# A change to a kernel

A Trainium2 kernel in raw Bass for eight cores. Each change is traced through the code before it is run; then its result is given, and at the end why.

## The inputs

From the reference program:

~~~python
kernel_name = 'mk_seq_postln_d1_jaxref_2048_e02376'
def setup_inputs(seed: int = 0):
    np.random.seed(seed)
    _w = jnp.asarray
    def _L0_attn_setup():
        import jax, jax.numpy as jnp
        import numpy as np
        D_MODEL = 2048
        NUM_HEADS = 16
        HEAD_DIM = D_MODEL // NUM_HEADS
        LAYER_IDX = 0
        NUM_LAYERS = 13
        REINIT_LAMBDA = 0.8
        def _heads(t, B, S):
            return t.reshape(B, S, NUM_HEADS, HEAD_DIM).transpose(0, 2, 1, 3)
        key = jax.random.key(seed)
        ks = jax.random.split(key, 8)
        B, S = (2, 2048)
        x = jax.random.normal(ks[0], (B, S, D_MODEL), dtype=jnp.float32)
        init = 1.0 / np.sqrt(D_MODEL)
        def w(k):
            return jax.random.uniform(k, (D_MODEL, D_MODEL), dtype=jnp.float32, minval=-init, maxval=init)
        lam_init = REINIT_LAMBDA * ((LAYER_IDX + 1) / NUM_LAYERS)
        return {'x': x, 'q1_w': w(ks[1]), 'k1_w': w(ks[2]), 'q2_w': w(ks[3]), 'k2_w': w(ks[4]), 'v_w': w(ks[5]), 'o_w': w(ks[6]), 'lambda_param': jnp.full((NUM_HEADS,), lam_init, dtype=jnp.float32)}
    _L0_attn_in = _L0_attn_setup()
    def _L0_ffn_setup():
        import jax, jax.numpy as jnp
        import numpy as np
        EPS = 1e-07
        def per_token_quant_int8(x, eps=EPS):
            absmax = jnp.max(jnp.abs(x), axis=-1, keepdims=True)
            scale = jnp.maximum(absmax, eps) / 127.0
            q = jnp.clip(jnp.round(x / scale), -128, 127).astype(jnp.int8)
            return (q, scale)
        key = jax.random.key(seed)
        k1, k2, k3, k4 = jax.random.split(key, 4)
        B, S, IN, OUT = (4, 4096, 2048, 2048)
        x = jax.random.normal(k1, (B, S, IN), dtype=jnp.float32)
        weight = jax.random.randint(k2, (OUT, IN), -127, 128, dtype=jnp.int32).astype(jnp.int8)
        w_scale = jax.random.uniform(k3, (OUT, 1), dtype=jnp.float32) * 0.01 + 0.0001
        bias = jax.random.normal(k4, (OUT,), dtype=jnp.float32)
        return {'x': x, 'weight': weight, 'w_scale': w_scale, 'bias': bias}
    _L0_ffn_in = _L0_ffn_setup()
    _d = {
        "L0_attn_x": _L0_attn_in["x"],
        "L0_attn_q1_w": _L0_attn_in["q1_w"],
        "L0_attn_k1_w": _L0_attn_in["k1_w"],
        "L0_attn_q2_w": _L0_attn_in["q2_w"],
        "L0_attn_k2_w": _L0_attn_in["k2_w"],
        "L0_attn_v_w": _L0_attn_in["v_w"],
        "L0_attn_o_w": _L0_attn_in["o_w"],
        "L0_attn_lambda_param": _L0_attn_in["lambda_param"],
        "L0_ffn_weight": _L0_ffn_in["weight"],
        "L0_ffn_w_scale": _L0_ffn_in["w_scale"],
        "L0_ffn_bias": _L0_ffn_in["bias"],
    }
    _x0 = _d["L0_attn_x"]
    _d["L0_attn_x"] = jax.random.normal(jax.random.fold_in(jax.random.key(seed), 1), (8, 2048, 2048), dtype=_x0.dtype)
    del _x0
    return _d
~~~

## The kernel

This version passes the check below. Parts that the changes do not touch are left out, as marked.

~~~python
from contextlib import ExitStack
import numpy as np
import concourse.bass as bass
import concourse.mybir as mybir
from concourse.bass_utils import run_bass_kernel_spmd
F32 = mybir.dt.float32
BF16 = mybir.dt.bfloat16
F16 = mybir.dt.float16
I8 = mybir.dt.int8
AX = mybir.AxisListType.X
OP = mybir.AluOpType
AF = mybir.ActivationFunctionType
D = 2048
S = 2048
H = 16
NC_ = 16
NT = 16
NB = 4
NM = 5
GPH = NB * NM
NSTEP = H * NT
WSLOTS = 7
PVLAG = 8
NPC = 4
PCH = NC_ // NPC
NPRE = 3
HC = H - 1
FILL = (0, 8, 8, 8, 3, 12, 12, 12, 3, 8, 12, 12, 3, 12, 12, 12)
TB_MAJOR = (0, H - 1)
INV_SQRT_HD = 1.0 / np.sqrt(128.0)
MAGIC = 12582912.0
LN_EPS = 1e-5
Q_EPS = 1e-7
INV_D = 1.0 / 2048.0
INV127 = 1.0 / 127.0
def group_of(h, grp):
    if h in TB_MAJOR:
        return grp // NM, grp % NM
    return grp % NB, grp // NB
def group_at(h, tb, m):
    return GPH * h + (tb * NM + m if h in TB_MAJOR else m * NB + tb)
def fill_units():
    units, g = [], 0
    for i in range(NPRE):
        for qr in range(4):
            units.append([(i, qr, g, c) for c in range(HC if i == 0 else H)])
            g += 1
    head = units[0][:12] + units[1][:12] + units[0][12:] + units[1][12:]
    return head + [u for grp in units[2:] for u in grp]
FUNITS = fill_units()
NFG = 4 * NPRE
FREST = sum(FILL)
FMID = (FREST + len(FUNITS)) // 2
def first_moment(i):
    if i <= NPRE:
        return i + 1
    return 6 if i == NPRE + 1 else 2 * i - 1
def first_col(i):
    return 4 if 1 <= i < NPRE else 0
def last_moment(i):
    if i < 2:
        return 5 + 2 * i
    return min(2 * i + 4, i + NT + 1)
def fill_span(qt):
    return sum(FILL[:qt]), sum(FILL[:qt + 1])
def fill_groups(lo, hi):
    return [u[2] for u in FUNITS[lo:hi] if u[3] == (HC if u[0] == 0 else H) - 1]
def build_program():
    nc = bass.Bass("TRN2", target_bir_lowering=False)
    xt_d = nc.dram_tensor("xT", [NB, 128, NC_ * 512], F32, kind="ExternalInput").ap()
    x_d = nc.dram_tensor("x", [NT, 4, 128, 512], F32, kind="ExternalInput").ap()
    w_d = nc.dram_tensor("wqkv", [H * NM, NPC, 128, PCH * 128], F32, kind="ExternalInput").ap()
    wo_d = nc.dram_tensor("wo", [NC_, 4, 128, 512], F32, kind="ExternalInput").ap()
    wf_d = nc.dram_tensor("wffn", [NC_, 4, 128, 512], I8, kind="ExternalInput").ap()
    wob_d = nc.dram_tensor("wob", [NC_, 4, 128, 512], BF16).ap()
    wsb_d = nc.dram_tensor("wsb", [128, D], F32, kind="ExternalInput").ap()
    bb_d = nc.dram_tensor("bb", [128, D], F32, kind="ExternalInput").ap()
    lam_d = nc.dram_tensor("lam", [128, H], F32, kind="ExternalInput").ap()
    out_d = nc.dram_tensor("out", [S, D], F32, kind="ExternalOutput").ap()
    osc_d = nc.dram_tensor("osc", [NT, HC, 128, 128], BF16).ap()
    with ExitStack() as top:
        E = top.enter_context
        def sems(*names):
            return [E(nc.semaphore(n)) for n in names]
# ... lines 85 to 87 left out
        sPJ, sEV, sS, sEXP, sST, sD, sPV, sOE, sVT = sems(
            "sPJ", "sEV", "sS", "sEXP", "sST", "sD", "sPV", "sOE", "sVT")
# ... lines 90 to 95 left out
        sOC = [sOC0, sOC1]
        sPU, sPX, sOF0, sOF1 = sems("sPU", "sPX", "sOF0", "sOF1")
        sOF = [sOF0, sOF1]
        sXI = sems("sXI0", "sXI1", "sXI2", "sXI3")
        sXJ = sems("sXJ0", "sXJ1", "sXJ2", "sXJ3")
        sOS = sems("sOS0", "sOS1", "sOS2", "sOS3")
        sTQ = sems("sTQ0", "sTQ1")
        sA, sF, sZ, sSQ, sQ, sZ2, sVC, sNF, sNL, sRN, sGC, sFE = sems(
            "sA", "sF", "sZ", "sSQ", "sQ", "sZ2", "sVC", "sNF", "sNL", "sRN", "sGC", "sFE")
        scale_all = E(nc.sbuf_tensor("scale_all", [128, NT], F32))
        o15 = E(nc.sbuf_tensor("o15", [128, S], BF16))
        xw = E(nc.sbuf_tensor("xw", [128, NC_ * S], BF16))
        psS = [E(nc.psum_tensor("psS0", [128, 1024], F32)), E(nc.psum_tensor("psS1", [128, 1024], F32))]
        psP = E(nc.psum_tensor("psP", [128, 1024], F32))
        psO = E(nc.psum_tensor("psO", [128, 1024], F32))
        blk = E(nc.Block())
        with ExitStack() as pc:
            C = pc.enter_context
            xr = [C(nc.sbuf_tensor(f"xr{i}", [128, D], F32)) for i in range(2)]
            oc = C(nc.sbuf_tensor("oc", [128, 2 * HC * 128], BF16))
            xr.append(C(nc.sbuf_tensor("xr2", [128, D], F32)))
            wf = C(nc.sbuf_tensor("wf", [128, NC_ * D], BF16))
            xr.append(C(nc.sbuf_tensor("xr3", [128, D], F32)))
            wsb = C(nc.sbuf_tensor("wsb_sb", [128, D], F32))
            bb = C(nc.sbuf_tensor("bb_sb", [128, D], F32))
            qb = C(nc.sbuf_tensor("qb", [128, D], BF16))
            tf = C(nc.sbuf_tensor("tf", [128, 1024], F32))
            qt_ = [C(nc.sbuf_tensor("qT0", [128, NC_, 128], BF16))]
            f16 = C(nc.sbuf_tensor("f16", [128, 1024], F16))
            qt_.append(C(nc.sbuf_tensor("qT1", [128, NC_, 128], BF16)))
            dump = C(nc.sbuf_tensor("dump", [128, 1024], BF16))
            st = C(nc.sbuf_tensor("st", [128, 16], F32))
            stp = C(nc.sbuf_tensor("stp", [128, 4 * NPRE], F32))
            mv = C(nc.sbuf_tensor("mv", [128, 4], F32))
            lv = C(nc.sbuf_tensor("lv", [128, 16], F32))
        with ExitStack() as pa:
            A = pa.enter_context
            wr = A(nc.sbuf_tensor("wr", [128, WSLOTS * 2048], BF16))
            qk = [A(nc.sbuf_tensor("qk0", [128, 4 * S], BF16))]
            vt = A(nc.sbuf_tensor("vt", [128, 2 * S], BF16))
            vv = [A(nc.sbuf_tensor("vv0", [128, NT, 128], BF16))]
            p1 = A(nc.sbuf_tensor("p1", [128, 4 * S], BF16))
            p2 = A(nc.sbuf_tensor("p2", [128, 3 * S], BF16))
            dt = [A(nc.sbuf_tensor("dt0", [128, NT, 512], BF16)), A(nc.sbuf_tensor("dt1", [128, NT, 512], BF16))]
            qk.append(A(nc.sbuf_tensor("qk1", [128, 4 * S], BF16)))
            vv.append(A(nc.sbuf_tensor("vv1", [128, NT, 128], BF16)))
            ot = A(nc.sbuf_tensor("ot", [128, 1024], BF16))
            lam_sb = A(nc.sbuf_tensor("lam_sb", [128, H], F32))
            neglam = A(nc.sbuf_tensor("neglam", [128, H], F32))
            acc = A(nc.sbuf_tensor("acc", [128, 16], F32))
            ss = A(nc.sbuf_tensor("ss", [128, 4], F32))
            rr = A(nc.sbuf_tensor("rr", [128, 4], F32))
            gg = A(nc.sbuf_tensor("gg", [128, 2], F32))
            def add_fill(ve, g):
                i, qr = g // 4, g % 4
                ve.wait_ge(sPU, g + 1)
                if qr == 0:
                    ve.wait_ge(sXI[i], 16)
                z = xr[i][:, qr * 512:(qr + 1) * 512]
                ve.scalar_tensor_tensor(z, psP[:, (g % 2) * 512:(g % 2) * 512 + 512], 1.0, z, OP.mult, OP.add,
                                        accum_out=stp[:, g:g + 1]).then_inc(sPX, 1)
            banks = [psP[:, 0:512], psP[:, 512:1024], psO[:, 0:512], psO[:, 512:1024],
                     psS[0][:, 0:512], psS[0][:, 512:1024], psS[1][:, 0:512], psS[1][:, 512:1024]]
            def vturned(h):
                return 16 * (NB + h)
            def wcount(i):
                return 16 * (i // WSLOTS + (0 if i % WSLOTS < NM else 1))
            def dest(h, tb, m):
                if m == 0:
                    return vt[:, (h % 2) * S + tb * 512:(h % 2) * S + (tb + 1) * 512]
                return qk[h % 2][:, (m - 1) * S + tb * 512:(m - 1) * S + (tb + 1) * 512]
            @blk.gpsimd
            def _(g):
                def wload(i):
                    g.dma_start(
                        out=wr[:, (i % WSLOTS) * 2048:(i % WSLOTS + 1) * 2048].rearrange("p (q t) -> p q t", q=NPC),
                        in_=w_d[i].rearrange("q p t -> p q t")).then_inc(sW[i % WSLOTS], 16)
                def xpiece(tb, p):
                    w = PCH * 512
                    g.dma_start(out=xw[:, tb * 8192 + p * w:tb * 8192 + (p + 1) * w],
                                in_=xt_d[tb][:, p * w:(p + 1) * w]).then_inc(sX[tb][p], 16)
                def wpiece(i, p):
                    w = PCH * 128
                    g.dma_start(out=wr[:, i * 2048 + p * w:i * 2048 + (p + 1) * w],
                                in_=w_d[i, p]).then_inc(sX[0][p], 16)
                for n in range(NB * NPC):
                    tb, p = n // NPC, n % NPC
                    if tb >= 1:
                        ob, op = (n - 3) // NPC, (n - 3) % NPC
                        g.wait_ge(sX[ob][op], 16 * (NM + 1) if ob == 0 else 16)
                    xpiece(tb, p)
                    if tb == 0:
                        for i in range(NM):
                            wpiece(i, p)
                wload(5)
                wload(6)
                for i in range(WSLOTS, H * NM):
                    old = i - WSLOTS
                    freed = group_at(old // NM, NB - 1, old % NM) + 1
                    g.wait_ge(sPJ, max(freed, GPH + 2 * old) if old < 2 * WSLOTS else freed)
                    if wcount(i) > 16:
                        g.wait_ge(sW[i % WSLOTS], wcount(i) - 16)
                    wload(i)
                    if i % 4 == 0 and i >= 16:
                        g.dma_start(out=wob_d[i // 4 - 4], in_=wo_d[i // 4 - 4]).then_inc(sWC, 16)
            @blk.sync
            def _(sy):
                sy.dma_start(out=lam_sb[:], in_=lam_d).then_inc(sLAM, 16)
                def vtrans(h, tb, n):
                    sy.wait_ge(sEV, group_at(h, tb + n - 1, 0) + 1)
                    if tb == 0:
                        if h >= 2:
                            sy.wait_ge(sPV, NB * (h - 1))
                        if h >= 1:
                            sy.wait_ge(sVT, vturned(h - 1))
                    sy.dma_start_transpose(out=vv[h % 2][:, 4 * tb:4 * (tb + n), :],
                                           in_=vt[:, (h % 2) * S + tb * 512:(h % 2) * S + (tb + n) * 512]
                                           ).then_inc(sVT, 16)
                def dtrans(s):
                    b, j = s // 4, s % 4
                    sy.wait_ge(sD, s + 1)
                    if b >= 1:
                        sy.wait_ge(sDT[j], 16 * b)
                    if b >= 2:
                        sy.wait_ge(sPV, b - 1)
                    sy.dma_start_transpose(
                        out=dt[b % 2][:, :, j * 128:(j + 1) * 128],
                        in_=p1[:, j * S:(j + 1) * S]).then_inc(sDT[j], 16)
                def owrite(b):
                    h, qb = b // 4, b % 4
                    sy.wait_ge(sOE, b + 1)
                    if b >= 2:
                        sy.wait_ge(sOW[b % 2], 16 * (b // 2))
                    sy.dma_start(
                        out=osc_d[qb * 4:qb * 4 + 4, h].rearrange("j p t -> p j t"),
                        in_=ot[:, (b % 2) * 512:(b % 2) * 512 + 512].rearrange("p (j t) -> p j t", j=4),
                    ).then_inc(sOW[b % 2], 16)
                def vstep(h):
                    return max((group_at(h, NB - 1, 0) - GPH * h + 1) * NC_ // 20, PVLAG - 3)
                for tb in range(NB):
                    vtrans(0, tb, 1)
                for s in range(NSTEP):
                    dtrans(s)
                    if s // NT + 1 < H and s % NT == vstep(s // NT + 1):
                        vtrans(s // NT + 1, 0, NB)
                    if s % 4 == 3 and s >= PVLAG + 1 and (s - PVLAG - 1) // 4 < NB * HC:
                        owrite((s - PVLAG - 1) // 4)
            @blk.tensor
            def _(te):
                def proj_first(tb, p, m):
                    g = tb * NM + m
                    if m == 0:
                        if tb == 0 and p == 0:
                            te.wait_ge(sX[0][1], 16 * (NM + 1))
                        te.wait_ge(sX[tb][p], 16 * (NM + 1) if tb == 0 else 16)
                    if p == 0 and g >= 8:
                        te.wait_ge(sEV, g - 7)
# ... lines 253 to 256 left out
                    if p == NPC - 1:
                        mm.then_inc(sPJ, 1)
                def proj(h, u):
                    grp, c = u // NC_, u % NC_
# ... lines 261 to 273 left out
                def score(s, j):
# ... lines 275 to 282 left out
                    for n in range(2):
                        k0 = (2 * a + 1) * S + half * 1024 + n * 512
                        mm = te.matmul(psS[k % 2][:, n * 512:(n + 1) * 512], q,
                                       qk[h % 2][:, k0:k0 + 512], start=True, stop=True)
                    mm.then_inc(sS, 1)
                def pv(b, kt):
                    h = b // 4
                    if kt == 0:
                        for j in range(4):
                            te.wait_ge(sDT[j], 16 * (b + 1))
                        te.wait_ge(sVT, vturned(h))
                        if b >= 2:
                            te.wait_ge(sOE, b - 1)
# ... lines 296 to 298 left out
                    if kt == NT - 1:
                        mm.then_inc(sPV, 1)
                for tb in range(NB):
                    for p in range(NPC):
                        for m in range(NM):
                            proj_first(tb, p, m)
                def fill(n):
                    i, qr, g, c = FUNITS[n]
                    if c == 0:
                        if g % 4 == 0:
                            te.wait_ge(sOF[i % 2], 16 * (i // 2 + 1))
                        te.wait_ge(sEV, GPH * H)
                        if g >= 2:
                            te.wait_ge(sPX, g - 1)
                    if g == 0 and c % 4 == 0:
                        te.wait_ge(sWO[c // 4], 64)
                    if c == HC:
                        te.wait_ge(sOE, NB * HC + 1)
                        lhs = o15[:, i * 128:(i + 1) * 128]
                    else:
                        lhs = oc[:, (i % 2) * HC * 128 + c * 128:(i % 2) * HC * 128 + (c + 1) * 128]
                    last = c == (HC if i == 0 else H) - 1
                    mm = te.matmul(psP[:, (g % 2) * 512:(g % 2) * 512 + 512], lhs,
                                   xw[:, c * D + qr * 512:c * D + (qr + 1) * 512], start=(c == 0), stop=last)
# ... lines 323 to 342 left out
                for half in range(2):
                    te.wait_ge(sEXP, 4 * NSTEP - 1 + half)
                    te.wait_ge(sOE, NB * HC + 1)
                    for n in range(2):
                        mm = te.matmul(psS[half][:, n * 512:(n + 1) * 512], o15[:, 0:128],
                                       xw[:, HC * D + half * 1024 + n * 512:HC * D + half * 1024 + (n + 1) * 512],
                                       start=True, stop=True)
                    mm.then_inc(sA, 1)
                for u in range(FMID, len(FUNITS)):
                    fill(u)
# ... lines 353 to 355 left out
            def _(sc):
                def oevac(b):
                    sc.wait_ge(sPV, b + 1)
                    if 2 <= b < NB * HC:
                        sc.wait_ge(sOW[b % 2], 16 * (b // 2))
                    sc.copy(ot[:, (b % 2) * 512:(b % 2) * 512 + 512] if b < NB * HC
                            else o15[:, (b % NB) * 512:(b % NB) * 512 + 512],
                            psO[:, (b % 2) * 512:(b % 2) * 512 + 512]).then_inc(sOE, 1)
                for s in range(NSTEP):
                    for j in range(4):
                        k = 4 * s + j
                        a, half = j // 2, j % 2
                        if j == 0 and s >= 4:
                            sc.wait_ge(sDT[s % 4], 16 * (s // 4))
                        if j == 2 and s >= 3:
                            sc.wait_ge(sD, s - 2)
                        sc.wait_ge(sS, k + 1)
                        base = (s % 4) * S if a == 0 else (s % 3) * S
                        out = (p1 if a == 0 else p2)[:, base + half * 1024:base + half * 1024 + 1024]
                        sc.activation(out, psS[k % 2][:], AF.Exp, scale=INV_SQRT_HD,
                                      accum_out=acc[:, (s % 4) * 4 + j:(s % 4) * 4 + j + 1]).then_inc(sEXP, 1)
                        if j == 1 and s >= PVLAG + 1 and (s - PVLAG - 1) % 4 == 0:
                            oevac((s - PVLAG - 1) // 4)
            @blk.vector
            def _(ve):
                def evac(g):
# ... lines 382 to 384 left out
                    if tb == 0 and m == 0 and h >= 2:
                        ve.wait_ge(sVT, vturned(h - 2))
                    src = banks[g % 8] if h == 0 else psP[:, (g % 2) * 512:(g % 2) * 512 + 512]
                    ve.tensor_copy(dest(h, tb, m), src).then_inc(sEV, 1)
                def combine(s):
                    h, r = s // NT, s % 2
                    a4 = (s % 4) * 4
                    pa_, pb_ = p1[:, (s % 4) * S:(s % 4 + 1) * S], p2[:, (s % 3) * S:(s % 3 + 1) * S]
                    ve.wait_ge(sEXP, 4 * s + 4)
                    ve.tensor_tensor(ss[:, 2 * r:2 * r + 2], acc[:, a4:a4 + 4:2], acc[:, a4 + 1:a4 + 4:2],
                                     OP.add).then_inc(sST, 1)
                    ve.wait_ge(sST, 4 * s + 1)
                    ve.reciprocal(rr[:, 2 * r:2 * r + 2], ss[:, 2 * r:2 * r + 2]).then_inc(sST, 1)
                    ve.wait_ge(sST, 4 * s + 2)
                    ve.tensor_scalar(gg[:, r:r + 1], rr[:, 2 * r + 1:2 * r + 2], neglam[:, h:h + 1], None,
                                     OP.mult).then_inc(sST, 1)
                    ve.tensor_scalar(pa_, pa_, rr[:, 2 * r:2 * r + 1], None, OP.mult).then_inc(sST, 1)
                    ve.wait_ge(sST, 4 * s + 4)
                    ve.scalar_tensor_tensor(pa_, pb_, gg[:, r:r + 1], pa_, OP.mult, OP.add).then_inc(sD, 1)
                ve.wait_ge(sLAM, 16)
                ve.tensor_scalar(neglam[:], lam_sb[:], -1.0, None, OP.mult)
# ... lines 406 to 417 left out
                combine(NSTEP - 1)
                for g in fill_groups(FREST, FMID):
                    add_fill(ve, g)
        psA = psS
        psF = [[psP, psO], psS]
        @blk.gpsimd
        def _(g):
            def woload(c):
                g.wait_ge(sPJ, group_at(H - 1, c // 4, NM - 1) + 1)
                g.dma_start(out=xw[:, c * D:(c + 1) * D].rearrange("p (q t) -> p q t", q=4),
                            in_=wob_d[c].rearrange("q p t -> p q t")).then_inc(sWO[c // 4], 16)
            def ocfirst(i):
                b = NB * (HC - 1) + i // 4
                g.wait_ge(sOW[b % 2], 16 * (b // 2 + 1))
                if i >= 2:
                    g.wait_ge(sPU, 4 * (i - 1))
                    g.wait_ge(sOF[i % 2], 16 * (i // 2))
                g.dma_start(
                    out=oc[:, (i % 2) * HC * 128:(i % 2 + 1) * HC * 128].rearrange("p (h t) -> p h t", h=HC),
                    in_=osc_d[i].rearrange("h p t -> p h t")).then_inc(sOF[i % 2], 16)
            def xload(i):
                g.dma_start(out=xr[i % 4][:].rearrange("p (q t) -> p q t", q=4),
                            in_=x_d[i].rearrange("q p t -> p q t")).then_inc(sXI[i % 4], 16)
            def wfload(c):
                g.dma_start(out=wf[:, c * D:(c + 1) * D].rearrange("p (q t) -> p q t", q=4),
                            in_=wf_d[c].rearrange("q p t -> p q t")).then_inc(sWF[c // 4], 16)
            def at_step(qt):
                g.wait_ge(sS, 4 * (NT * HC + qt))
            g.wait_ge(sWC, 16 * NC_)
            for c in range(8):
                woload(c)
            ocfirst(0)
            for c in range(8, NC_):
                woload(c)
            xload(0)
            at_step(4)
            ocfirst(1)
            xload(1)
            ocfirst(2)
            at_step(8)
            xload(2)
            g.wait_ge(sVT, 16 * (NB + H - 1))
            g.wait_ge(sPV, NB * HC)
            for c in range(6):
                at_step(9 + c)
                wfload(c)
            ocfirst(3)
            g.wait_ge(sPV, NB * H - 1)
            for c in range(14, 16):
                wfload(c)
            g.wait_ge(sD, NSTEP)
            for c in range(11, 14):
                wfload(c)
            gn = [0]
            def tick(inst):
                gn[0] += 1
                inst.then_inc(sGC, 1)
                g.wait_ge(sGC, gn[0])
            def moments(n, scol, col):
                g.wait_ge(sSQ, 2 * n)
                m, e = mv[:, 0:1], mv[:, 1:2]
                var, r0, t = (lv[:, col + j:col + j + 1] for j in range(3))
                r, nb = lv[:, col + 4:col + 5], lv[:, col + 5:col + 6]
                tick(g.tensor_tensor(mv[:, 2:4], st[:, scol:scol + 2], st[:, scol + 2:scol + 4], OP.add))
                tick(g.tensor_scalar(mv[:, 0:2], mv[:, 2:4], INV_D, None, OP.mult))
                tick(g.tensor_tensor(t, m, m, OP.mult))
                tick(g.tensor_tensor(t, e, t, OP.subtract))
                tick(g.tensor_scalar(var, t, LN_EPS, None, OP.add))
                tick(g.tensor_tensor(r0, var, lv[:, 15:16], OP.pow))
                tick(g.tensor_tensor(t, r0, r0, OP.mult))
                tick(g.tensor_tensor(t, t, var, OP.mult))
                tick(g.tensor_scalar(t, t, -0.5, 1.5, OP.mult, OP.add))
                tick(g.tensor_tensor(r, r0, t, OP.mult))
                tick(g.tensor_tensor(t, m, r, OP.mult))
                g.tensor_scalar(nb, t, -1.0, None, OP.mult).then_inc(sRN, 1)
            def first(i):
                if 1 <= i < NPRE:
                    g.wait_ge(sPX, 4 * i + 4)
                    tick(g.tensor_tensor(st[:, 4:8:2], stp[:, 4 * i:4 * i + 2], stp[:, 4 * i + 2:4 * i + 4], OP.add))
                moments(first_moment(i), first_col(i), 0)
            tick(g.memset(lv[:, 15:16], -0.5))
            first(0)
            for j in range(4):
# ... lines 501 to 503 left out
            first(1)
            first(2)
            first(3)
            for i in range(NT):
                moments(last_moment(i), 8 + 4 * (i % 2), 8)
                if i == 0:
                    first(4)
                if 2 <= i < NT - 3:
                    first(i + 3)
        @blk.sync
        def _(sy):
            def ocload(i):
                if i == 4:
                    sy.wait_ge(sPU, NFG)
                else:
                    sy.wait_ge(sA, 2 * (i - 3))
                if i >= 6:
                    sy.wait_ge(sOC[i % 2], 16 * (i // 2 - 2))
                sy.dma_start(
                    out=oc[:, (i % 2) * HC * 128:(i % 2 + 1) * HC * 128].rearrange("p (h t) -> p h t", h=HC),
                    in_=osc_d[i].rearrange("h p t -> p h t")).then_inc(sOC[i % 2], 16)
            def qtrans(i):
                sy.wait_ge(sQ, 2 * (i + 1))
                if i >= 2:
                    sy.wait_ge(sF, 2 * (i - 1))
                    sy.wait_ge(sTQ[i % 2], 16 * (i // 2))
                sy.dma_start_transpose(out=qt_[i % 2][:], in_=qb[:]).then_inc(sTQ[i % 2], 16)
            def xload(i):
                sy.wait_ge(sOS[i % 4], 32 * (i // 4))
                sy.dma_start(out=xr[i % 4][:].rearrange("p (q t) -> p q t", q=4),
                             in_=x_d[i].rearrange("q p t -> p q t")).then_inc(sXJ[i % 4], 16)
            def store(i):
                for half in range(2):
                    sy.wait_ge(sNL, 2 * i + half + 1)
                    sy.dma_start(out=out_d[i * 128:(i + 1) * 128, half * 1024:(half + 1) * 1024],
                                 in_=xr[i % 4][:, half * 1024:(half + 1) * 1024]).then_inc(sOS[i % 4], 16)
            sy.wait_ge(sOW[0], 16 * NB * HC // 2)
            sy.wait_ge(sOW[1], 16 * NB * HC // 2)
            ocload(4)
            sy.wait_ge(sPV, NB * H)
            sy.dma_start(out=xr[3][:].rearrange("p (q t) -> p q t", q=4),
                         in_=x_d[3].rearrange("q p t -> p q t")).then_inc(sXJ[3], 16)
# ... lines 546 to 560 left out
        def _(te):
            def outproj(i):
                if i == NPRE:
                    te.wait_ge(sOF[i % 2], 16 * (i // 2 + 1))
                else:
                    te.wait_ge(sOC[i % 2], 16 * (i // 2 - 1))
                te.wait_ge(sOE, NB * HC + 1 + i // 4)
                for half in range(2):
                    te.wait_ge(sZ, 2 * (i - NPRE) + half + 1)
                    for c in range(NC_):
                        lhs = (o15[:, i * 128:(i + 1) * 128] if c == HC else
                               oc[:, (i % 2) * HC * 128 + c * 128:(i % 2) * HC * 128 + (c + 1) * 128])
                        for n in range(2):
                            mm = te.matmul(
                                psA[half][:, n * 512:(n + 1) * 512], lhs,
                                xw[:, c * D + half * 1024 + n * 512:c * D + half * 1024 + (n + 1) * 512],
                                start=(c == 0), stop=(c == NC_ - 1))
                    mm.then_inc(sA, 1)
            def ffn(i):
                te.wait_ge(sTQ[i % 2], 16 * (i // 2 + 1))
                for half in range(2):
                    if i == 0:
                        te.wait_ge(sPX, NFG)
                        te.wait_ge(sOE, NB * H)
                    elif i == NT - 2:
                        te.wait_ge(sZ, 2 * (NT - NPRE + 1))
                    elif i == NT - 1:
                        te.wait_ge(sFE, 2 * (i - 2) + half + 1)
                    else:
                        te.wait_ge(sFE, 2 * (i - 1) + half + 1)
                    for c in range(NC_):
                        if i == 0 and half == 0 and c % 4 == 0:
                            te.wait_ge(sWF[c // 4], 64)
                        for n in range(2):
                            mm = te.matmul(
                                psF[i == NT - 2][half][:, n * 512:(n + 1) * 512],
                                qt_[i % 2][:, c, :],
                                wf[:, c * D + half * 1024 + n * 512:c * D + half * 1024 + (n + 1) * 512],
                                start=(c == 0), stop=(c == NC_ - 1))
                    mm.then_inc(sF, 1)
            outproj(NPRE)
            for i in range(NT):
                ffn(i)
                if i == 0:
                    outproj(NPRE + 1)
                if i >= 2 and i + NPRE < NT:
                    outproj(i + NPRE)
        @blk.scalar
        def _(sc):
            nsq = [0]
            def squares(i, half, col):
                nsq[0] += 1
                if nsq[0] >= 2:
                    sc.wait_ge(sSQ, nsq[0] - 1)
                sc.activation(dump[:], xr[i % 4][:, half * 1024:(half + 1) * 1024], AF.Square,
                              accum_out=st[:, col + 2 * half + 1:col + 2 * half + 2]).then_inc(sSQ, 1)
            def normalise(i, n, col, sem):
                sc.wait_ge(sRN, n)
                for half in range(2):
                    y = xr[i % 4][:, half * 1024:(half + 1) * 1024]
                    sc.activation(y, y, AF.Identity, scale=lv[:, col + 4:col + 5],
                                  bias=lv[:, col + 5:col + 6]).then_inc(sem, 1)
            def first_norm(i):
                for half in range(2):
                    if 1 <= i < NPRE:
                        sc.wait_ge(sPX, 4 * i + 2 * half + 2)
                    else:
                        sc.wait_ge(sZ, 2 * (i if i == 0 else i - NPRE + 1) + half + 1)
                    squares(i, half, first_col(i))
                normalise(i, first_moment(i), 0, sNF)
            def last_norm(i):
                for half in range(2):
                    sc.wait_ge(sZ2, 2 * i + half + 1)
                    squares(i, half, 8 + 4 * (i % 2))
                normalise(i, last_moment(i), 8, sNL)
            first_norm(0)
            for b in range(NB * H - 2, NB * H):
                sc.wait_ge(sPV, b + 1)
                sc.copy(o15[:, (b % NB) * 512:(b % NB + 1) * 512],
                        psO[:, (b % 2) * 512:(b % 2 + 1) * 512]).then_inc(sOE, 1)
            first_norm(1)
            first_norm(2)
            first_norm(3)
            for i in range(NT):
                last_norm(i)
                if i == 0:
                    first_norm(4)
                if 2 <= i < NT - 3:
                    first_norm(i + 3)
        @blk.vector
        def _(ve):
            vn = [0]
            def tick(inst):
                vn[0] += 1
                inst.then_inc(sVC, 1)
            def fence():
                ve.wait_ge(sVC, vn[0])
            def add_x(i, half):
                k = 2 * (i if i == 0 else i - NPRE + 1) + half
                ve.wait_ge(sA, k + 1)
                if half == 0:
                    if i == 0:
                        ve.wait_ge(sPX, 4)
                    elif i == NPRE:
                        ve.wait_ge(sXJ[i], 16)
                    else:
                        ve.wait_ge(sXJ[i % 4], 16 * (i // 4 + (1 if i % 4 == NPRE else 0)))
                z = xr[i % 4][:, half * 1024:(half + 1) * 1024]
                ve.scalar_tensor_tensor(z, psA[half][:], 1.0, z, OP.mult, OP.add,
                                        accum_out=st[:, 2 * half:2 * half + 1]).then_inc(sZ, 1)
            def quantise(i):
                y = xr[i % 4][:]
                am, inv = lv[:, 6:7], lv[:, 7:8]
                ve.wait_ge(sNF, 2 * i + 2)
                tick(ve.tensor_reduce(am, y, AX, OP.max, apply_absolute_value=True))
                fence()
                tick(ve.tensor_scalar(scale_all[:, i:i + 1], am, Q_EPS, INV127, OP.max, OP.mult))
                fence()
                tick(ve.reciprocal(inv, scale_all[:, i:i + 1]))
                fence()
                if i >= 1:
                    ve.wait_ge(sTQ[(i - 1) % 2], 16 * ((i - 1) // 2 + 1))
                for half in range(2):
                    hs = slice(half * 1024, (half + 1) * 1024)
                    tick(ve.tensor_scalar(tf[:], xr[i % 4][:, hs], inv, MAGIC, OP.mult, OP.add))
                    fence()
                    ve.tensor_scalar(qb[:, hs], tf[:], MAGIC, None, OP.subtract).then_inc(sQ, 1)
                    ve.wait_ge(sQ, 2 * i + half + 1)
            def add_ffn(i, half):
                hs = slice(half * 1024, (half + 1) * 1024)
                z = xr[i % 4][:, hs]
                c = 8 + 4 * (i % 2) + 2 * half
                if i >= 2:
                    ve.wait_ge(sNL, 2 * (i - 1))
                ve.wait_ge(sF, 2 * i + half + 1)
                ve.scalar_tensor_tensor(tf[:], psF[i == NT - 2][half][:], scale_all[:, i:i + 1], wsb[:, hs],
                                        OP.mult, OP.mult).then_inc(sFE, 1)
                ve.wait_ge(sFE, 2 * i + half + 1)
                tick(ve.tensor_tensor(f16[:], tf[:], bb[:, hs], OP.add))
                fence()
                ve.scalar_tensor_tensor(z, f16[:], 1.0, z, OP.mult, OP.add,
                                        accum_out=st[:, c:c + 1]).then_inc(sZ2, 1)
                ve.wait_ge(sZ2, 2 * i + half + 1)
            add_x(0, 0)
            add_x(0, 1)
# ... lines 706 to 713 left out
            for i in range(NT):
                if i == NT - 3:
                    quantise(NT - 1)
                add_ffn(i, 0)
                add_ffn(i, 1)
                if i < 2:
                    quantise(i + 3)
                if 3 <= i < NT - 3:
                    quantise(i + 2)
# ... lines 723 to 725 left out
                if 2 <= i < NT - 3:
                    add_x(i + 3, 0)
                    add_x(i + 3, 1)
    return nc
_NC_CACHE = None
def kernel(L0_attn_x, L0_attn_q1_w, L0_attn_k1_w, L0_attn_q2_w, L0_attn_k2_w,
           L0_attn_v_w, L0_attn_o_w, L0_attn_lambda_param,
           L0_ffn_weight, L0_ffn_w_scale, L0_ffn_bias):
    global _NC_CACHE
    B = L0_attn_x.shape[0]
    def head_major(w):
        wt = np.ascontiguousarray(np.asarray(w).T)
        return wt.reshape(16, 128, 16, 128).transpose(2, 1, 0, 3)
    parts = [head_major(w) for w in (L0_attn_v_w, L0_attn_q1_w, L0_attn_k1_w,
                                     L0_attn_q2_w, L0_attn_k2_w)]
    wqkv = np.stack(parts, axis=1).reshape(16 * 5, 128, 4, 4 * 128)
    wqkv = np.ascontiguousarray(wqkv.transpose(0, 2, 1, 3))
    def quarters(a):
        return np.ascontiguousarray(a.reshape(16, 128, 4, 512).transpose(0, 2, 1, 3))
    wo = quarters(np.asarray(L0_attn_o_w).T)
    wffn = quarters(np.asarray(L0_ffn_weight).T)
    wsb = np.ascontiguousarray(np.broadcast_to(
        np.asarray(L0_ffn_w_scale)[:, 0][None, :], (128, 2048)))
    bb = np.ascontiguousarray(np.broadcast_to(
        np.asarray(L0_ffn_bias)[None, :], (128, 2048)))
    lam = np.ascontiguousarray(np.broadcast_to(
        np.asarray(L0_attn_lambda_param)[None, :], (128, 16)))
    if _NC_CACHE is None:
        _NC_CACHE = build_program()
    nc = _NC_CACHE
    in_maps = []
    for b in range(B):
        xb = np.ascontiguousarray(np.asarray(L0_attn_x[b]))
        xt = xb.T.reshape(16, 128, 4, 512).transpose(2, 1, 0, 3)
        in_maps.append({
            "xT": np.ascontiguousarray(xt).reshape(4, 128, 16 * 512),
            "x": quarters(xb),
            "wqkv": wqkv, "wo": wo, "wffn": wffn,
            "wsb": wsb, "bb": bb, "lam": lam,
        })
    res = run_bass_kernel_spmd(nc, in_maps, core_ids=list(range(8)))
    out = np.stack([np.asarray(r["out"]) for r in res.results], axis=0)
    return out.astype(np.float32)
~~~

## The check

Each version is built for the chip and then run in the instruction-level simulator with its race detector on. The run must end, and the outputs must be finite and agree with the reference within bounds. A version can fail by a data race, a semaphore race, a deadlock, NaN or inf, wrong values, a read of memory that it has not written, or a refusal by the build. The simulator fills memory that was never written with NaN and refuses most reads of bytes that still belong to an earlier tile.

## Change 1, to the kernel above

~~~diff
--- before.py
+++ after.py
@@ -25,7 +25,7 @@
 PCH = NC_ // NPC
 NPRE = 3
 HC = H - 1
-FILL = (0, 8, 8, 8, 3, 12, 12, 12, 3, 8, 12, 12, 3, 12, 12, 12)
+FILL = (3, 12, 9, 0, 3, 12, 12, 12, 3, 12, 12, 12, 3, 12, 12, 12)
 TB_MAJOR = (0, H - 1)
 INV_SQRT_HD = 1.0 / np.sqrt(128.0)
 MAGIC = 12582912.0
@@ -45,8 +45,9 @@
         for qr in range(4):
             units.append([(i, qr, g, c) for c in range(HC if i == 0 else H)])
             g += 1
-    head = units[0][:12] + units[1][:12] + units[0][12:] + units[1][12:]
-    return head + [u for grp in units[2:] for u in grp]
+    for a, b, n in ((0, 1, 12), (4, 5, HC)):
+        units[a], units[b] = units[a][:n] + units[b][:n], units[a][n:] + units[b][n:]
+    return [u for grp in units for u in grp]
 FUNITS = fill_units()
 NFG = 4 * NPRE
 FREST = sum(FILL)
@@ -77,7 +78,7 @@
     bb_d = nc.dram_tensor("bb", [128, D], F32, kind="ExternalInput").ap()
     lam_d = nc.dram_tensor("lam", [128, H], F32, kind="ExternalInput").ap()
     out_d = nc.dram_tensor("out", [S, D], F32, kind="ExternalOutput").ap()
-    osc_d = nc.dram_tensor("osc", [NT, HC, 128, 128], BF16).ap()
+    osc_d = nc.dram_tensor("osc", [NT, 128, HC * 128], BF16).ap()
     with ExitStack() as top:
         E = top.enter_context
         def sems(*names):
@@ -100,8 +101,8 @@
         sXJ = sems("sXJ0", "sXJ1", "sXJ2", "sXJ3")
         sOS = sems("sOS0", "sOS1", "sOS2", "sOS3")
         sTQ = sems("sTQ0", "sTQ1")
-        sA, sF, sZ, sSQ, sQ, sZ2, sVC, sNF, sNL, sRN, sGC, sFE = sems(
-            "sA", "sF", "sZ", "sSQ", "sQ", "sZ2", "sVC", "sNF", "sNL", "sRN", "sGC", "sFE")
+        sA, sF, sZ, sSQ, sQ, sZ2, sVC, sNF, sNL, sNE, sVAR, sSD, sRN, sGC, sFE = sems(
+            "sA", "sF", "sZ", "sSQ", "sQ", "sZ2", "sVC", "sNF", "sNL", "sNE", "sVAR", "sSD", "sRN", "sGC", "sFE")
         scale_all = E(nc.sbuf_tensor("scale_all", [128, NT], F32))
         o15 = E(nc.sbuf_tensor("o15", [128, S], BF16))
         xw = E(nc.sbuf_tensor("xw", [128, NC_ * S], BF16))
@@ -111,10 +112,17 @@
         blk = E(nc.Block())
         with ExitStack() as pc:
             C = pc.enter_context
-            xr = [C(nc.sbuf_tensor(f"xr{i}", [128, D], F32)) for i in range(2)]
-            oc = C(nc.sbuf_tensor("oc", [128, 2 * HC * 128], BF16))
-            xr.append(C(nc.sbuf_tensor("xr2", [128, D], F32)))
-            wf = C(nc.sbuf_tensor("wf", [128, NC_ * D], BF16))
+            xr1 = C(nc.sbuf_tensor("xr1", [128, D], F32))
+            oc1 = C(nc.sbuf_tensor("oc1", [128, HC * 128], BF16))
+            st = C(nc.sbuf_tensor("st", [128, 16], F32))
+            stp = C(nc.sbuf_tensor("stp", [128, 4 * NPRE], F32))
+            mv = C(nc.sbuf_tensor("mv", [128, 4], F32))
+            lv = C(nc.sbuf_tensor("lv", [128, 16], F32))
+            xr0 = C(nc.sbuf_tensor("xr0", [128, D], F32))
+            xr = [xr0, xr1, C(nc.sbuf_tensor("xr2", [128, D], F32))]
+            wfa = C(nc.sbuf_tensor("wfa", [128, 4 * D], BF16))
+            oc = [C(nc.sbuf_tensor("oc0", [128, HC * 128], BF16)), oc1]
+            wfb = C(nc.sbuf_tensor("wfb", [128, (NC_ - 4) * D], BF16))
             xr.append(C(nc.sbuf_tensor("xr3", [128, D], F32)))
             wsb = C(nc.sbuf_tensor("wsb_sb", [128, D], F32))
             bb = C(nc.sbuf_tensor("bb_sb", [128, D], F32))
@@ -124,10 +132,6 @@
             f16 = C(nc.sbuf_tensor("f16", [128, 1024], F16))
             qt_.append(C(nc.sbuf_tensor("qT1", [128, NC_, 128], BF16)))
             dump = C(nc.sbuf_tensor("dump", [128, 1024], BF16))
-            st = C(nc.sbuf_tensor("st", [128, 16], F32))
-            stp = C(nc.sbuf_tensor("stp", [128, 4 * NPRE], F32))
-            mv = C(nc.sbuf_tensor("mv", [128, 4], F32))
-            lv = C(nc.sbuf_tensor("lv", [128, 16], F32))
         with ExitStack() as pa:
             A = pa.enter_context
             wr = A(nc.sbuf_tensor("wr", [128, WSLOTS * 2048], BF16))
@@ -160,6 +164,8 @@
                 return 16 * (NB + h)
             def wcount(i):
                 return 16 * (i // WSLOTS + (0 if i % WSLOTS < NM else 1))
+            def wf_at(c, lo, hi):
+                return wfa[:, c * D + lo:c * D + hi] if c < 4 else wfb[:, (c - 4) * D + lo:(c - 4) * D + hi]
             def dest(h, tb, m):
                 if m == 0:
                     return vt[:, (h % 2) * S + tb * 512:(h % 2) * S + (tb + 1) * 512]
@@ -227,7 +233,7 @@
                     if b >= 2:
                         sy.wait_ge(sOW[b % 2], 16 * (b // 2))
                     sy.dma_start(
-                        out=osc_d[qb * 4:qb * 4 + 4, h].rearrange("j p t -> p j t"),
+                        out=osc_d[qb * 4:qb * 4 + 4, :, h * 128:(h + 1) * 128].rearrange("j p t -> p j t"),
                         in_=ot[:, (b % 2) * 512:(b % 2) * 512 + 512].rearrange("p (j t) -> p j t", j=4),
                     ).then_inc(sOW[b % 2], 16)
                 def vstep(h):
@@ -316,7 +322,7 @@
                         te.wait_ge(sOE, NB * HC + 1)
                         lhs = o15[:, i * 128:(i + 1) * 128]
                     else:
-                        lhs = oc[:, (i % 2) * HC * 128 + c * 128:(i % 2) * HC * 128 + (c + 1) * 128]
+                        lhs = oc[i % 2][:, c * 128:(c + 1) * 128]
                     last = c == (HC if i == 0 else H) - 1
                     mm = te.matmul(psP[:, (g % 2) * 512:(g % 2) * 512 + 512], lhs,
                                    xw[:, c * D + qr * 512:c * D + (qr + 1) * 512], start=(c == 0), stop=last)
@@ -418,6 +424,28 @@
                 combine(NSTEP - 1)
                 for g in fill_groups(FREST, FMID):
                     add_fill(ve, g)
+        def moments(e, tick, n, scol, col, late=0):
+            e.wait_ge(sSQ, 2 * n)
+            m, x2 = mv[:, 0:1], mv[:, 1:2]
+            var, r0, t = (lv[:, col + j:col + j + 1] for j in range(3))
+            r, nb = lv[:, col + 4:col + 5], lv[:, col + 5:col + 6]
+            tick(e.tensor_tensor(mv[:, 2:4], st[:, scol:scol + 2], st[:, scol + 2:scol + 4], OP.add))
+            tick(e.tensor_scalar(mv[:, 0:2], mv[:, 2:4], INV_D, None, OP.mult))
+            tick(e.tensor_tensor(t, m, m, OP.mult))
+            tick(e.tensor_tensor(t, x2, t, OP.subtract))
+            if late:
+                e.tensor_scalar(var, t, LN_EPS, None, OP.add).then_inc(sVAR, 1)
+                e.wait_ge(sSD, late)
+                tick(e.reciprocal(r0, lv[:, col + 3:col + 4]))
+            else:
+                tick(e.tensor_scalar(var, t, LN_EPS, None, OP.add))
+                tick(e.tensor_tensor(r0, var, lv[:, 15:16], OP.pow))
+            tick(e.tensor_tensor(t, r0, r0, OP.mult))
+            tick(e.tensor_tensor(t, t, var, OP.mult))
+            tick(e.tensor_scalar(t, t, -0.5, 1.5, OP.mult, OP.add))
+            tick(e.tensor_tensor(r, r0, t, OP.mult))
+            tick(e.tensor_tensor(t, m, r, OP.mult))
+            e.tensor_scalar(nb, t, -1.0, None, OP.mult).then_inc(sRN, 1)
         psA = psS
         psF = [[psP, psO], psS]
         @blk.gpsimd
@@ -432,36 +460,49 @@
                 if i >= 2:
                     g.wait_ge(sPU, 4 * (i - 1))
                     g.wait_ge(sOF[i % 2], 16 * (i // 2))
-                g.dma_start(
-                    out=oc[:, (i % 2) * HC * 128:(i % 2 + 1) * HC * 128].rearrange("p (h t) -> p h t", h=HC),
-                    in_=osc_d[i].rearrange("h p t -> p h t")).then_inc(sOF[i % 2], 16)
+                g.dma_start(out=oc[i % 2][:], in_=osc_d[i]).then_inc(sOF[i % 2], 16)
             def xload(i):
                 g.dma_start(out=xr[i % 4][:].rearrange("p (q t) -> p q t", q=4),
                             in_=x_d[i].rearrange("q p t -> p q t")).then_inc(sXI[i % 4], 16)
             def wfload(c):
-                g.dma_start(out=wf[:, c * D:(c + 1) * D].rearrange("p (q t) -> p q t", q=4),
+                g.dma_start(out=wf_at(c, 0, D).rearrange("p (q t) -> p q t", q=4),
                             in_=wf_d[c].rearrange("q p t -> p q t")).then_inc(sWF[c // 4], 16)
-            def at_step(qt):
-                g.wait_ge(sS, 4 * (NT * HC + qt))
+            def at_step(h, qt):
+                g.wait_ge(sS, 4 * (NT * h + qt))
+            g.wait_ge(sPJ, GPH * HC)
+            at_step(HC - 1, 1)
+            xload(0)
             g.wait_ge(sWC, 16 * NC_)
             for c in range(8):
+                at_step(HC - 1, 4 + c)
                 woload(c)
+            g.wait_ge(sVT, vturned(HC - 1))
             ocfirst(0)
-            for c in range(8, NC_):
+            for c in range(8, 12):
+                at_step(HC - 1, 12 + (c - 8) // 2)
                 woload(c)
-            xload(0)
-            at_step(4)
+            for c in range(12, 15):
+                woload(c)
+            at_step(HC, 3)
+            woload(15)
             ocfirst(1)
+            at_step(HC, 5)
             xload(1)
+            at_step(HC, 8)
             ocfirst(2)
-            at_step(8)
+            at_step(HC, 9)
             xload(2)
-            g.wait_ge(sVT, 16 * (NB + H - 1))
-            g.wait_ge(sPV, NB * HC)
-            for c in range(6):
-                at_step(9 + c)
+            for c in range(2):
+                at_step(HC, 11 + 2 * c)
                 wfload(c)
             ocfirst(3)
+            at_step(HC, 14)
+            wfload(2)
+            at_step(HC, 15)
+            g.wait_ge(sVT, vturned(HC))
+            g.wait_ge(sPV, NB * HC)
+            for c in range(3, 6):
+                wfload(c)
             g.wait_ge(sPV, NB * H - 1)
             for c in range(14, 16):
                 wfload(c)
@@ -473,28 +514,11 @@
                 gn[0] += 1
                 inst.then_inc(sGC, 1)
                 g.wait_ge(sGC, gn[0])
-            def moments(n, scol, col):
-                g.wait_ge(sSQ, 2 * n)
-                m, e = mv[:, 0:1], mv[:, 1:2]
-                var, r0, t = (lv[:, col + j:col + j + 1] for j in range(3))
-                r, nb = lv[:, col + 4:col + 5], lv[:, col + 5:col + 6]
-                tick(g.tensor_tensor(mv[:, 2:4], st[:, scol:scol + 2], st[:, scol + 2:scol + 4], OP.add))
-                tick(g.tensor_scalar(mv[:, 0:2], mv[:, 2:4], INV_D, None, OP.mult))
-                tick(g.tensor_tensor(t, m, m, OP.mult))
-                tick(g.tensor_tensor(t, e, t, OP.subtract))
-                tick(g.tensor_scalar(var, t, LN_EPS, None, OP.add))
-                tick(g.tensor_tensor(r0, var, lv[:, 15:16], OP.pow))
-                tick(g.tensor_tensor(t, r0, r0, OP.mult))
-                tick(g.tensor_tensor(t, t, var, OP.mult))
-                tick(g.tensor_scalar(t, t, -0.5, 1.5, OP.mult, OP.add))
-                tick(g.tensor_tensor(r, r0, t, OP.mult))
-                tick(g.tensor_tensor(t, m, r, OP.mult))
-                g.tensor_scalar(nb, t, -1.0, None, OP.mult).then_inc(sRN, 1)
             def first(i):
                 if 1 <= i < NPRE:
                     g.wait_ge(sPX, 4 * i + 4)
                     tick(g.tensor_tensor(st[:, 4:8:2], stp[:, 4 * i:4 * i + 2], stp[:, 4 * i + 2:4 * i + 4], OP.add))
-                moments(first_moment(i), first_col(i), 0)
+                moments(g, tick, first_moment(i), first_col(i), 0)
             tick(g.memset(lv[:, 15:16], -0.5))
             first(0)
             for j in range(4):
@@ -504,11 +528,11 @@
             first(1)
             first(2)
             first(3)
-            for i in range(NT):
-                moments(last_moment(i), 8 + 4 * (i % 2), 8)
+            for i in range(NT - 3):
+                moments(g, tick, last_moment(i), 8 + 4 * (i % 2), 8)
                 if i == 0:
                     first(4)
-                if 2 <= i < NT - 3:
+                if i >= 2:
                     first(i + 3)
         @blk.sync
         def _(sy):
@@ -519,9 +543,7 @@
                     sy.wait_ge(sA, 2 * (i - 3))
                 if i >= 6:
                     sy.wait_ge(sOC[i % 2], 16 * (i // 2 - 2))
-                sy.dma_start(
-                    out=oc[:, (i % 2) * HC * 128:(i % 2 + 1) * HC * 128].rearrange("p (h t) -> p h t", h=HC),
-                    in_=osc_d[i].rearrange("h p t -> p h t")).then_inc(sOC[i % 2], 16)
+                sy.dma_start(out=oc[i % 2][:], in_=osc_d[i]).then_inc(sOC[i % 2], 16)
             def qtrans(i):
                 sy.wait_ge(sQ, 2 * (i + 1))
                 if i >= 2:
@@ -534,7 +556,10 @@
                              in_=x_d[i].rearrange("q p t -> p q t")).then_inc(sXJ[i % 4], 16)
             def store(i):
                 for half in range(2):
-                    sy.wait_ge(sNL, 2 * i + half + 1)
+                    if i == NT - 1 and half == 1:
+                        sy.wait_ge(sNE, 1)
+                    else:
+                        sy.wait_ge(sNL, 2 * i + half + 1)
                     sy.dma_start(out=out_d[i * 128:(i + 1) * 128, half * 1024:(half + 1) * 1024],
                                  in_=xr[i % 4][:, half * 1024:(half + 1) * 1024]).then_inc(sOS[i % 4], 16)
             sy.wait_ge(sOW[0], 16 * NB * HC // 2)
@@ -569,7 +594,7 @@
                     te.wait_ge(sZ, 2 * (i - NPRE) + half + 1)
                     for c in range(NC_):
                         lhs = (o15[:, i * 128:(i + 1) * 128] if c == HC else
-                               oc[:, (i % 2) * HC * 128 + c * 128:(i % 2) * HC * 128 + (c + 1) * 128])
+                               oc[i % 2][:, c * 128:(c + 1) * 128])
                         for n in range(2):
                             mm = te.matmul(
                                 psA[half][:, n * 512:(n + 1) * 512], lhs,
@@ -595,7 +620,7 @@
                             mm = te.matmul(
                                 psF[i == NT - 2][half][:, n * 512:(n + 1) * 512],
                                 qt_[i % 2][:, c, :],
-                                wf[:, c * D + half * 1024 + n * 512:c * D + half * 1024 + (n + 1) * 512],
+                                wf_at(c, half * 1024 + n * 512, half * 1024 + (n + 1) * 512),
                                 start=(c == 0), stop=(c == NC_ - 1))
                     mm.then_inc(sF, 1)
             outproj(NPRE)
@@ -615,8 +640,11 @@
                 sc.activation(dump[:], xr[i % 4][:, half * 1024:(half + 1) * 1024], AF.Square,
                               accum_out=st[:, col + 2 * half + 1:col + 2 * half + 2]).then_inc(sSQ, 1)
             def normalise(i, n, col, sem):
+                if sem is sNL and i >= NT - 3:
+                    sc.wait_ge(sVAR, i + 4 - NT)
+                    sc.activation(lv[:, col + 3:col + 4], lv[:, col:col + 1], AF.Sqrt).then_inc(sSD, 1)
                 sc.wait_ge(sRN, n)
-                for half in range(2):
+                for half in range(1 if n == 2 * NT else 2):
                     y = xr[i % 4][:, half * 1024:(half + 1) * 1024]
                     sc.activation(y, y, AF.Identity, scale=lv[:, col + 4:col + 5],
                                   bias=lv[:, col + 5:col + 6]).then_inc(sem, 1)
@@ -655,6 +683,9 @@
                 inst.then_inc(sVC, 1)
             def fence():
                 ve.wait_ge(sVC, vn[0])
+            def settle(inst):
+                tick(inst)
+                fence()
             def add_x(i, half):
                 k = 2 * (i if i == 0 else i - NPRE + 1) + half
                 ve.wait_ge(sA, k + 1)
@@ -716,6 +747,8 @@
                     quantise(NT - 1)
                 add_ffn(i, 0)
                 add_ffn(i, 1)
+                if i >= NT - 3:
+                    moments(ve, settle, last_moment(i), 8 + 4 * (i % 2), 8, i + 4 - NT)
                 if i < 2:
                     quantise(i + 3)
                 if 3 <= i < NT - 3:
@@ -726,6 +759,9 @@
                 if 2 <= i < NT - 3:
                     add_x(i + 3, 0)
                     add_x(i + 3, 1)
+            ve.wait_ge(sRN, 2 * NT)
+            y = xr[(NT - 1) % 4][:, 1024:2048]
+            ve.tensor_scalar(y, y, lv[:, 12:13], lv[:, 13:14], OP.mult, OP.add).then_inc(sNE, 1)
     return nc
 _NC_CACHE = None
 def kernel(L0_attn_x, L0_attn_q1_w, L0_attn_k1_w, L0_attn_q2_w, L0_attn_k2_w,
~~~

### Trace

1. Hunks in order.
- `FILL`: the first four entries become 3, 12, 9, 0 and entry 9 becomes 12; this feeds `FREST` and `FMID`.
- `fill_units`: groups 4 and 5 (both `psP` banks) are interleaved as well as 0 and 1.
- `osc_d` becomes `[NT, 128, HC*128]`.
- New semaphores `sNE`, `sVAR`, `sSD`.
- Phase-C SBUF is reordered: `oc` splits into `oc0`/`oc1`, `wf` into `wfa`/`wfb`, and `st`, `stp`, `mv`, `lv` move forward. All alias phase-A tensors.
- `wf_at`, `owrite` and the `lhs` in `fill` are re-indexed.
- `moments` is shared, with a `late` path.
- GpSimd load schedule: `at_step(h, qt)`, earlier `xload(0)`, moved waits on `sVT` and `sPV`.
- GpSimd moments stop at `NT - 3`.
- `ocload`, `store` (`sNE`), `outproj` and `ffn` are adapted.
- `normalise` gains a Sqrt and does one half at n = 32.
- Vector gains `settle`, the late moments and a final normalise.

2. Aliasing in KiB per partition, taking both stacks as starting at one base, in declaration order.
- Phase A: wr 0–28 (slots of 4), qk0 28–44, vt 44–52, vv0 52–56, p1 56–72, p2 72–84, dt0 84–100, dt1 100–116, qk1 116–132, vv1 132–136, ot 136–138, small tensors after.
- New phase C: xr1 0–8, oc1 8–11.75, the four small tensors 192 B up to about 11.94, xr0 11.94–19.94, xr2 19.94–27.94, wfa 27.94–43.94, oc0 43.94–47.69, wfb 47.69–95.69, xr3 95.69–103.69.
- The phase-C byte total is unchanged, since 16+48 = 64 and 2×3.75 = 7.5.

3. `xload(0)` writes over wr slots 2 (tail), 3 and 4.
- Weight i uses slot i % 7. Head 15 has weights 75–79 in slots 5, 6, 0, 1, 2.
- Slots 3 and 4 last hold weights 73 and 74 (head 14), covered by `sPJ >= 300`.
- Does the start of xr0 touch weight 79 in slot 2? oc1 ends at byte 12032. Adding 64+48+16+64 = 192 gives 12224, against the slot end at 12288.
- With tight packing xr0 starts 64 B inside slot 2. With 32-byte rounding: st 12032–12096, stp 12096–12144 (next start 12160), mv 12160–12176 (next start 12192), lv 12192–12256, so xr0 starts at 12256 and still overlaps by 32 B. With 64-byte rounding there are four slots of 64 B, and xr0 starts at exactly 12288.
- The allocator's alignment is not printed, and the Trainium skill does not say what it is. 12032 + 4×64 = 12288 lands exactly on the boundary, which suggests a 64-byte unit but does not prove it.

4. If the overlap of step 3 exists, what follows?
- `xload(0)` is issued on the same queue after `wload(79)`, with no wait on `sW[2]` or on head 15's projection. The waits are only `sPJ >= 300` and `sS >= 4*(224+1)`.
- The Trainium skill page "DMA: Bandwidth & Descriptors" states that two DMAs on one queue are not ordered, so this would be a race.
- It stays conditional on the alignment.

5. Other early loads.
- `ocfirst(0)` writes oc0 over the first half of vt (h even, 44–48). The new `g.wait_ge(sVT, vturned(14))` covers the transpose of head 14, and each vtrans from head 1 on waits on the previous count.
- At 64-byte packing oc0 begins at 44 exactly. Otherwise it reaches into the tail of qk0, which head 14's scores still read. This is the same condition as step 3.
- `ocfirst(1)` and `xload(1)` write over slots 2, 0 and 1. They come after `woload(15)`, which waits `sPJ >= group_at(15,3,4)+1 = 320`, so all projections are done.
- `xload(2)` writes over slots 5 and 6, later still.
- `wfload(0..2)` goes into wfa over qk0. Head 14's scores finished before `sS >= 4*(240+11)`.
- `wfload(3)` also lies in qk0. c = 4 covers 47.75–51.75 (vt, odd half) and c = 5 covers 51.75–55.75 (vv0). Both follow `sVT >= vturned(15) = 304` and `sPV >= 60`.
- c = 14 covers 87.75–91.75 and c = 15 covers 91.75–95.75, both dt0, last read by pv(62). `sPV >= 63` covers them.
- c = 11..13 covers 75.75–87.75 (p2 and dt0), after `sD >= 256`.
- c = 6..10 covers 55.75–75.75 (p1) and is loaded in unprinted lines. The old offsets were 31.5+4c, the new are 31.75+4c, so c = 10 still ends within p2.
- xr3 moves from 95.5 to 95.75 and loads after `sPV >= 64`.

6. Can the GpSimd waits deadlock against `fill`?
- The loop placing fills among steps is left out. `sum(FILL)` goes from 138 to 142, out of 60+128 = 188 units, so FMID = 165.
- `woload(0)` needs `sPJ >= 305`, and head 15's projection runs during head 14. The `at_step(14, ·)` thresholds depend only on PE scores.
- The first fill at step 0 of head 15 needs `sOF[0]`. `ocfirst(0)` waits for owrite(56), issued at s = 235, so this is met before s = 240.
- Steps 0–2 take 24 units: c < 12 of groups 0 and 1, needing only `sWO[0..2]`.
- Step 3 takes none. Step 4 takes c = 12.., needing `sWO[3]`. `woload(15)` waits `sS >= 972`, which means steps 0–2 of head 15 are scored, so it is met.
- Units 60 onward (tile 1): the cumulative counts are 3, 15, 24, 24, 27, 39, 51, 63, so they start in step 7. `ocfirst(1)` is long issued by then.
- `ocfirst(2)` waits `sPU >= 4`, reached at unit 59.
- Tile 2 starts at unit 124. The counts continue 66, 78, 90, 102, 105, 117, 129, so that is step 14 (and 141 at the last step).
- Correction: these entries sum to 141, not 142, so FMID = 164.
- `ocfirst(3)` needs `sPU >= 8` at unit 123, in step 14, after `at_step(15,13)`. No cycle appears.

7. Interleaving groups 4 and 5.
- The order is g4 c0–14, g5 c0–14, g4 c15, g5 c15.
- g5's start waits `sPX >= 4` (group 3 evacuated), and the two groups use separate banks. The last units keep the order g4, g5, so `sPU` still counts in g order.
- Units 90 and 91 need `sOE >= 61`. oevac(60) falls at s = 249, step 9, and unit 90 falls in step 11.

8. Moving `st`, `stp`, `mv`, `lv` into slot 2.
- `stp` is first written by `add_fill` after `sPU`, which follows `sEV >= 320`, so weight 79 has been consumed.
- The `lv` memset comes after the `sPJ >= 320` wait on GpSimd.

9. Late moments, i = 13, 14, 15.
- `last_moment` gives 30, 31, 32. GpSimd ends with last(12) = 28 and first(15) = 29.
- `mv` is shared. Vector's moments(13) waits `sSQ >= 60`. ScalarE issues those squares after `normalise` waited `sRN >= 29`, so GpSimd is finished and the `sRN` increments stay ordered.
- `quantise(15)` precedes it and needs only `sNF`.
- The var write (`sVAR` 1) leads to Sqrt into `lv[:, 11]` (`sSD` 1), then the reciprocal. The later read of var is ordered through `sSD`.
- Overwriting r and nb for i = 14: `add_ffn(14)` waits `sNL >= 26` only, but `sSD >= 2` comes from a Sqrt queued behind normalise(13). The Trainium skill page "PSUM — Partial Sum Buffer" calls ScalarE's queue strict FIFO. The squares that signal `sSQ >= 62` also follow those reads.
- The `t` read by the var instruction is done before `sVAR` fires. The `nb` instruction of the previous trip is followed by many fenced ones.

10. Final half.
- n = 32 occurs only for last(15), since `first_moment` tops out at 29.
- Vector waits `sRN >= 32` before reading `lv[:, 12:14]`, and squares(15, 1) finished by `sSQ >= 64`.
- `store(15)` waits `sNL >= 31` and `sNE >= 1`, both reachable.
- The `osc_d` slice `[j, p, h*128:]` matches `oc[:, c*128:]`.

11. Weighing. No certain fault appears in the printed lines. The riskiest access is `xload(0)` beside weight 79. It is closed by `g.wait_ge(sPJ, GPH * HC)` provided xr0 begins at byte 12288, and the sum fits a 64-byte unit exactly. With a smaller unit the first failure would be a data race. The forecast is a pass, with moderate confidence.

Verdict before the run: it passes the check (chance of passing: 62 in 100).

### Result

The version failed with a data race.

~~~text
RaceCondition: Single-core race (core 0)
WRITE(xr0) without proper synchronization with prior op WRITE(wr) that updates sW2 to 176, but this WRITE only waited on sW2 >= 160. Both are SDMA packets (numbered per (queue, engine) ring, over the whole run, in the order their producers registered them): prior is packets on SWDGE queue 0 (qPoolDynamic) engines 0,1,2,3,4,5,6,7,8,9,10,11,12,13,14,15 (#126 on engine 0); current is packets on SWDGE queue 0 (qPoolDynamic) engines 0,1,2,3,4,5,6,7,8,9,10,11,12,13,14,15 (#127 on engine 0): same ring (engine 0), but no packet from #126 up to (not including) #127 carries DMB or WB, and a bit on the l [cut]
Prior Instruction I-325 :  PL DMACopy out=[dt.bfloat16@wr_set+4096:[[14336, 128], [512, 4], [1, 512]]] in=[dt.float32@wqkv_set+20709376:[[512, 128], [65536, 4], [1, 512]]] queue=qPoolDynamic mode=Copy oob_is_err=True cce_op=AluOpType.bypass single_packet=False ant_dge_precooked=False  update:S[sW2]+=16
Current Instruction I-17611 :  PL DMACopy out=[dt.float32@xr0_set:[[2048, 128], [512, 4], [1, 512]]] in=[dt.float32@x_set:[[512, 128], [65536, 4], [1, 512]]] queue=qPoolDynamic mode=Copy oob_is_err=True cce_op=AluOpType.bypass single_packet=False ant_dge_precooked=False  update:S[sXI0]+=16
~~~

## Trying a fix

Steps 3 and 4 found this fault. In the message, `sW2` to 176 is `wload(79)`; `xload(0)` had only 160 behind it, so `xr0` starts inside slot 2. Widening `stp` and `mv` to 64 bytes supplies 256 bytes and keeps the early load.

~~~diff
--- before.py
+++ after.py
@@ -116,6 +116,6 @@
             oc1 = C(nc.sbuf_tensor("oc1", [128, HC * 128], BF16))
             st = C(nc.sbuf_tensor("st", [128, 16], F32))
-            stp = C(nc.sbuf_tensor("stp", [128, 4 * NPRE], F32))
-            mv = C(nc.sbuf_tensor("mv", [128, 4], F32))
+            stp = C(nc.sbuf_tensor("stp", [128, 16], F32))
+            mv = C(nc.sbuf_tensor("mv", [128, 16], F32))
             lv = C(nc.sbuf_tensor("lv", [128, 16], F32))
             xr0 = C(nc.sbuf_tensor("xr0", [128, D], F32))
~~~

Four small tensors of 64 bytes put `xr0` at byte 12288 whether the allocator packs tightly or rounds to 32 or 64, so it covers slots 3 and 4 alone, which `sPJ >= 300` frees. `oc0` then starts at 44 KiB, clear of `qk0`. The printed tensors total 212800 bytes, near the usable 208 KiB but below it. A second fault behind this one, in the late moments or the left-out loads, remains the main risk. Chance of passing: 83 in 100.

The patched version passed the check.

The run confirms that 256 bytes for the four small tensors end the race (the patched version was not run on a chip). This cures the fault by placement, adds no wait and keeps the early `xload(0)`. It widens the two tensors by 64 bytes per partition in all and leaves no margin: `xr0` begins where slot 2 ends. The patch fits each packing considered, so the pass does not tell which one the allocator uses.

## Why change 1 failed

The Trainium skill page "DMA: Bandwidth & Descriptors" gives the rule: two DMAs on one queue are unordered without a completion wait. Before the change, `xload(0)` came after `woload(15)` and its wait `sPJ >= 320`, so all of head 15's weights had landed and been read.

The layout had a second fault, which no run reported. With `xr0` short of byte 12288, `oc0` began inside the tail of `qk0`, and `ocfirst(0)` waits for no end of head 14's scores, which read that tail. The same bytes of padding move `oc0` to 45056, where `qk0` ends.

A chip is exposed too (not run). Groups up to 319 still read weight 79. By the two packings of step 3 that overlap, the last 16 or 32 weight values per partition, or the first 8 or 16 of x, can be overwritten.

The trace in hindsight. Step 3 computed the overlap for two of its three packings, and step 4 named the race. Step 11 then set it aside with "the sum fits a 64-byte unit exactly".

That assumed that the layout had been sized correctly and chose the alignment that made it so. No printed line of the kernel gives a 64-byte unit, and the printed sizes sum to 192 B against the 256 B needed. No wait for `sW[2] >= 176` or `sPJ >= 320` precedes `xload(0)`, so a race was the better-supported forecast even with the unit unknown.

Step 5 carried the same assumption into its `wfload` offsets (47.75 KiB onward). These hold for the patched version and are 32 or 64 B too high for the failing one. Step 2 had packed the same tensors tightly (`xr0` at 11.94 KiB), so its offsets from `xr0` on do not match those of step 5.

Step 6 gave the old `sum(FILL)` as 138; it is 137. Its corrected 141 and FMID = 164 stand. Step 9 says that `quantise(15)` "needs only `sNF`"; the code also waits on `sTQ[0]`, a wait that the change leaves as it was.

To carry over. When a change reorders SBUF tensors that alias an earlier phase and also moves a load earlier, add the offsets in bytes and find the last writer and reader of every byte the load touches. A boundary that is clear only under one unproven alignment, with no wait covering the neighbour, counts as open.
